# A change to a kernel

A Trainium2 kernel in Tile for eight cores. Each change is traced through the code before it is run; then its result is given, and at the end why.

## The reference

~~~python
import numpy as np
import jax
import jax.numpy as jnp
def _softmax(x, axis=-1):
    return jax.nn.softmax(x, axis=axis)
def _gelu(x):
    return jax.nn.gelu(x, approximate=True)
def _silu(x):
    return jax.nn.silu(x)
def _sigmoid(x):
    return jax.nn.sigmoid(x)
def _layernorm(x, axis=-1, eps=1e-5):
    m = jnp.mean(x, axis=axis, keepdims=True)
    v = jnp.var(x, axis=axis, keepdims=True)
    return (x - m) / jnp.sqrt(v + eps)
def _scatter_add(tgt, idx, src, axis=0):
    return tgt.at[idx].add(src)
def _segment_sum(src, seg, n):
    return jax.ops.segment_sum(src, seg, n)
kernel_name = 'mk_adj_preln_d1_adj_512_c73bf2'
def setup_float32(seed: int = 0):
    np.random.seed(seed)
    _w = jnp.asarray
    def _rec_inputs():
        import jax
        import jax.numpy as jnp
        _gk = jax.random.key(0)
        x = -0.0002928 + 1 * jax.random.normal(jax.random.fold_in(_gk, 1), (16, 1024, 512), jnp.float32)
        _w = (1.0 + jnp.arange(1024, dtype=jnp.float32)) ** -0.5
        _w = _w / _w.mean()
        _pij = jnp.clip(0.0078125 * _w[:, None] * _w[None, :], 0.0, 1.0)
        _a = jax.random.uniform(jax.random.fold_in(_gk, 2), (1024, 1024)) < _pij
        _a = jnp.logical_or(_a, jnp.eye(1024, dtype=bool))
        _af = _a.astype(jnp.float32)
        adj = _af
        return x, adj
    x, adj = _rec_inputs()
    def _L0_gnn_setup():
        import jax, jax.numpy as jnp
        import numpy as np
        B, N, D = (4, 2048, 512)
        H, HD = (8, 64)
        key = jax.random.key(0)
        ks = jax.random.split(key, 6)
        x = jax.random.normal(ks[0], (B, N, D), dtype=jnp.float32)
        adj = (jax.random.uniform(ks[1], (N, N)) < 0.1).astype(jnp.float32)
        adj = jnp.maximum(adj, jnp.eye(N, dtype=jnp.float32))
        s = 0.02
        Wq = jax.random.normal(ks[2], (D, H * HD), dtype=jnp.float32) * s
        Wk = jax.random.normal(ks[3], (D, H * HD), dtype=jnp.float32) * s
        Wv = jax.random.normal(ks[4], (D, H * HD), dtype=jnp.float32) * s
        bq = jnp.zeros((H * HD,), dtype=jnp.float32)
        bk = jnp.zeros((H * HD,), dtype=jnp.float32)
        bv = jnp.zeros((H * HD,), dtype=jnp.float32)
        return {'x': x, 'adj': adj, 'Wq': Wq, 'bq': bq, 'Wk': Wk, 'bk': bk, 'Wv': Wv, 'bv': bv}
    _L0_gnn_all = _L0_gnn_setup()
    _L0_gnn_in = {k: v for k, v in _L0_gnn_all.items() if k in ('Wq', 'bq', 'Wk', 'bk', 'Wv', 'bv', )}
    del _L0_gnn_all
    return {
        "x": x,
        "adj": adj,
        "L0_gnn_Wq": _L0_gnn_in["Wq"],
        "L0_gnn_bq": _L0_gnn_in["bq"],
        "L0_gnn_Wk": _L0_gnn_in["Wk"],
        "L0_gnn_bk": _L0_gnn_in["bk"],
        "L0_gnn_Wv": _L0_gnn_in["Wv"],
        "L0_gnn_bv": _L0_gnn_in["bv"],
    }
def reference_float32(x, adj, L0_gnn_Wq, L0_gnn_bq, L0_gnn_Wk, L0_gnn_bk, L0_gnn_Wv, L0_gnn_bv):
    import jax
    import jax.numpy as jnp
    def _L0_gnn_ref(x, adj, Wq, bq, Wk, bk, Wv, bv):
        import jax, jax.numpy as jnp
        import numpy as np
        B, N, D = (4, 2048, 512)
        H, HD = (8, 64)
        b, n, _ = x.shape
        q = (x @ Wq + bq).reshape(b, n, H, HD)
        k = (x @ Wk + bk).reshape(b, n, H, HD)
        v = (x @ Wv + bv).reshape(b, n, H, HD)
        scores = jnp.einsum('bihd,bjhd->bhij', q, k) / jnp.sqrt(jnp.float32(HD))
        mask = jnp.where(adj == 0, jnp.float32(-1000000000.0), jnp.float32(0.0))
        scores = scores + mask[None, None, :, :]
        weights = jax.nn.softmax(scores, axis=-1)
        out = jnp.einsum('bhij,bjhd->bihd', weights, v)
        return out.reshape(b, n, H * HD)
    h = jnp.maximum(_layernorm(x, axis=-1), 0.0)
    x = x + _L0_gnn_ref(h, adj, L0_gnn_Wq, L0_gnn_bq, L0_gnn_Wk, L0_gnn_bk, L0_gnn_Wv, L0_gnn_bv)
    return x
_drawn_inputs = setup_float32
def setup_float32(seed=0):
    import zlib
    import numpy as np
    out = dict(_drawn_inputs(seed))
    spreads = {'L0_gnn_bq': (0.0, 0.8), 'L0_gnn_bk': (0.0, 0.8), 'L0_gnn_bv': (0.0, 0.1)}
    factors = {'L0_gnn_Wq': 7.476, 'L0_gnn_Wk': 6.99}
    for name, (base, spread) in spreads.items():
        noise = np.random.default_rng([zlib.crc32(name.encode()), seed]).standard_normal(out[name].shape)
        drawn = base * np.exp(spread * noise) if base else spread * noise
        out[name] = jnp.asarray(drawn.astype(out[name].dtype))
    for name, factor in factors.items():
        out[name] = (out[name] * factor).astype(out[name].dtype)
    return out
def setup_inputs():
    return {k: jnp.asarray(v).astype(jnp.bfloat16) for k, v in setup_float32(0).items()}
def reference(**inputs):
    out = reference_float32(**{k: v.astype(jnp.float32) for k, v in inputs.items()})
    return jax.tree.map(lambda v: v.astype(jnp.bfloat16), out)
~~~

## The kernel

This version passes the check below.

~~~python
import concourse.bass as bass
import concourse.tile as tile
from concourse import mybir
from concourse.masks import make_identity
from concourse.libnrt import PhysicalAddress, get_dma_mask_from_physical, logical_to_physical_core_id
ACT = mybir.ActivationFunctionType
ALU = mybir.AluOpType
BF = mybir.dt.bfloat16
F32 = mybir.dt.float32
ET = mybir.EngineType
def input_shard_spec():
    return {}
def kernel(tc, ins, outs):
    nc = tc.nc
    units = [(0, hp, qh * 512, 512) for hp in range(4) for qh in range(2)]
    units += [(1, hp, qh * 512, 512) for qh in range(2) for hp in (0, 1)]
    units += [(1, 2, 0, 512), (1, 3, 0, 256), (1, 3, 256, 256)]
    units += [(1, hp, q0, 256) for q0 in (512, 768) for hp in (2, 3)]
    steps = [(u, i) for u, unit in enumerate(units) for i in range(unit[3] // 128)]
    first_step = [steps.index((u, 0)) for u in range(len(units))]
    pieces = [
        (0, range(0, 8), 0, 256),
        (0, range(0, 8), 256, 256),
        (1, range(0, 4), 0, 256),
        (1, range(4, 8), 0, 256),
        (1, range(0, 2), 256, 256),
        (1, range(2, 4), 256, 256),
        (1, range(4, 6), 256, 256),
        (1, range(6, 7), 256, 256),
        (1, range(7, 8), 256, 256),
    ]
    place = []
    for b, hp, q0, qn in units:
        own = range(q0 // 128, (q0 + qn) // 128)
        hits = []
        for c, (pb, ts, c0, cn) in enumerate(pieces):
            both = [t for t in own if t in ts]
            if pb == b and both and c0 <= hp * 128 < c0 + cn:
                hits.append((c, both[0] - own[0], len(both), both[0] - ts[0], hp * 128 - c0))
        place.append(hits)
    order = [(c, u) for u, hits in enumerate(place) for c, *_ in hits]
    opens = {c: min(u for d, u in order if d == c) for c in range(len(pieces))}
    closes = {c: max(u for d, u in order if d == c) for c in range(len(pieces))}
    with tc.sbuf_pool(name="flags", bufs=1) as fp:
        flags = fp.tile([128, 8], F32, name="flags")
        need = fp.tile([1, 1], mybir.dt.int32, name="need")
        fast_path(tc, ins, outs, units, steps, first_step, pieces, place, opens, closes, flags, need)
        bad = nc.values_load(need[0:1, 0:1], min_val=0, max_val=1)
        with tc.If(bad != 0):
            exact_path(tc, ins, outs)
def fast_path(tc, ins, outs, units, steps, first_step, pieces, place, opens, closes, flags, need):
    nc = tc.nc
    x, adj = ins["x"], ins["adj"]
    wq, wk, wv = ins["L0_gnn_Wq"], ins["L0_gnn_Wk"], ins["L0_gnn_Wv"]
    bq, bk, bv = ins["L0_gnn_bq"], ins["L0_gnn_bk"], ins["L0_gnn_bv"]
    out = outs[0]
    G, npieces = len(steps), len(pieces)
    with (
        tc.sbuf_pool(name="const", bufs=1) as cp,
        tc.sbuf_pool(name="work", bufs=1) as wp,
        tc.psum_pool(name="ps", bufs=1) as pp,
    ):
        lands = [
            nc.dram_tensor(f"land{c}", [8, 128, len(ts) * cn], BF, kind="Internal")[:]
            for c, (_, ts, _, cn) in enumerate(pieces[:4])
        ]
        xs = cp.tile([128, 16, 512], BF, name="xs")
        wq_s = cp.tile([128, 4, 512], BF, name="wq_s")
        wk_s = cp.tile([128, 4, 512], BF, name="wk_s")
        wv_s = cp.tile([128, 4, 512], BF, name="wv_s")
        bqk = cp.tile([128, 2, 4], BF, name="bqk")
        bv_s = cp.tile([128, 512], BF, name="bv_s")
        ident = cp.tile([128, 128], BF, name="ident")
        neghalf = cp.tile([128, 4], F32, name="neghalf")
        bqk32 = cp.tile([128, 2, 4], F32, name="bqk32")
        hT = [cp.tile([128, 8, 4, 128], BF, name=f"hT{b}") for b in range(2)]
        hn0 = cp.tile([128, 8, 512], BF, name="hn0")
        hn1 = cp.tile([128, 8, 512], BF, name="hn1")
        land4 = cp.tile([128, 8, 512], BF, name="land4")
        QT = [cp.tile([128, 4, 1024], BF, name=f"QT{b}") for b in range(2)]
        KT = [cp.tile([128, 4, 1024], BF, name=f"KT{b}") for b in range(2)]
        V = [cp.tile([128, 8, 8, 65], BF, name=f"V{b}") for b in range(2)]
        maskT = cp.tile([128, 8, 1024], BF, name="maskT")
        sum_all = cp.tile([128, 128], F32, name="sum_all")
        mv = cp.tile([128, 16, 2], F32, name="mv")
        rstd = cp.tile([128, 16], F32, name="rstd")
        lands = [a.rearrange("r p f -> p r f") for a in lands]
        lands += [land4[:], hT[0][:].rearrange("p t d q -> p t (d q)"), hn1[:]]
        lands += [hn0[:, 4 * k : 4 * k + 4, :].rearrange("p t (h f) -> p (t h) f", h=2) for k in range(2)]
        wqv = wq.rearrange("(k p) n -> p k n", p=128)
        for arm in tc.SwitchCoreId([ET.SP]):
            rank = arm.logical % 8
            xv = x.rearrange("b (t p) d -> p (b t) d", p=128)[:, rank * 16 : rank * 16 + 16, :]
            for t in range(4):
                nc.sync.dma_start(out=xs[:, t, :], in_=xv[:, t, :])
            nc.sync.dma_start(out=wq_s[:], in_=wqv)
            nc.sync.dma_start(out=wk_s[:], in_=wk.rearrange("(k p) n -> p k n", p=128))
            nc.sync.dma_start(out=xs[:, 4:6, :], in_=xv[:, 4:6, :])
            nc.sync.dma_start(out=xs[:, 6:8, :], in_=xv[:, 6:8, :])
            nc.sync.dma_start(out=wv_s[:], in_=wv.rearrange("(k p) n -> p k n", p=128))
            for t in range(8, 16, 4):
                nc.sync.dma_start(out=xs[:, t : t + 4, :], in_=xv[:, t : t + 4, :])
        nc.sync.dma_start_transpose(out=maskT[:, :, 0:512], in_=adj[0:512, :])
        nc.sync.dma_start_transpose(out=maskT[:, :, 512:1024], in_=adj[512:1024, :])
        warm = cp.tile([128, 512], BF, name="warm")
        nc.vector.memset(warm[:], 0.0)
        nc.vector.memset(flags[:], 1.0)
        with tc.manual_schedule(engines={ET.Pool}):
            make_identity(nc, ident[:])
            nc.gpsimd.memset(neghalf[:], -0.5)
            with nc.allow_non_contiguous_dma("bias"):
                nc.gpsimd.dma_start(out=bqk[:, 0, :], in_=bq.rearrange("(h p) -> p h", p=128))
                nc.gpsimd.dma_start(out=bqk[:, 1, :], in_=bk.rearrange("(h p) -> p h", p=128))
        def ln_stats(ts):
            sts = []
            for n, t in enumerate(ts):
                st = wp.tile([128, 6], F32, name="st", bufs=4)
                sts.append(st)
                nc.vector.bn_stats(out=st[:], in_=xs[:, t, :])
                if n:
                    nc.vector.bn_aggr(out=mv[:, t - 1, :], in_=sts[n - 1][:])
            nc.vector.bn_aggr(out=mv[:, ts[-1], :], in_=sts[-1][:])
        def ln_rstd(ts):
            r, n = rstd[:, ts[0] : ts[-1] + 1], len(ts)
            nc.gpsimd.tensor_scalar(
                out=r, in0=mv[:, ts[0] : ts[-1] + 1, 1], scalar1=1e-5, scalar2=1.0, op0=ALU.add, op1=ALU.mult
            )
            nc.gpsimd.tensor_tensor(out=r, in0=r, in1=neghalf[:, :n], op=ALU.pow)
        def psum(tag, shape, dt):
            return pp.tile(shape, dt, name="f_" + tag, tag="S" if tag == "S" else "FP", bufs=3 if tag == "S" else 2)
        def ln_norm(t, hn):
            nc.vector.tensor_scalar(
                out=hn, in0=xs[:, t, :], scalar1=mv[:, t, 0:1], scalar2=rstd[:, t : t + 1],
                op0=ALU.subtract, op1=ALU.mult,
            )
        def ln_turn(tag, t, hn, eng):
            ps = psum(tag, [128, 4, 128], BF)
            for d in range(4):
                nc.tensor.transpose(ps[:, d, :], hn[:, d * 128 : (d + 1) * 128], ident[:])
            relu(hT[0][:, t, :, :], ps[:], eng)
        def relu(dst, src, eng):
            if eng:
                nc.scalar.activation(dst, src, ACT.Relu)
            else:
                nc.vector.tensor_scalar(out=dst, in0=src, scalar1=0.0, scalar2=None, op0=ALU.max)
        def qk_tile(ps, which, t):
            w = wq_s if which == 0 else wk_s
            for d in range(4):
                nc.tensor.matmul(
                    ps[:, t * 128 : (t + 1) * 128], lhsT=w[:, d, 0:128], rhs=hT[0][:, t, d, :],
                    start=(t == 0 and d == 0), stop=(t == 3 and d == 3), skip_group_check=True,
                )
        def mask_ne(half, k0, n):
            m = maskT[:, k0 : k0 + n, half * 512 : (half + 1) * 512]
            nc.vector.tensor_scalar(out=m, in0=m, scalar1=0.0, scalar2=None, op0=ALU.not_equal)
        def bias_residual(t):
            nc.gpsimd.tensor_tensor(out=xs[:, t, :], in0=xs[:, t, :], in1=bv_s[:], op=ALU.add)
        def f_qk(tag, b, which, hp, half, eng=0):
            w = wq_s if which == 0 else wk_s
            ps = psum(tag, [128, 512], F32)
            for d in range(4):
                nc.tensor.matmul(
                    ps[:], lhsT=w[:, d, hp * 128 : (hp + 1) * 128], rhs=hT[b][:, 4 * half : 4 * half + 4, d, :],
                    start=(d == 0), stop=(d == 3),
                )
                if d == 1:
                    yield
            qk_out(ps, b, which, hp, half, eng)
        def qk_out(ps, b, which, hp, half, eng):
            dsl = (QT[b] if which == 0 else KT[b])[:, hp, half * 512 : (half + 1) * 512]
            if eng:
                nc.scalar.activation(dsl, ps[:], ACT.Identity, bias=bqk32[:, which, hp : hp + 1])
            else:
                nc.vector.tensor_scalar(
                    out=dsl, in0=ps[:], scalar1=bqk32[:, which, hp : hp + 1], scalar2=None, op0=ALU.add
                )
        def v_mms(ps, b, kt, ds=range(4)):
            for d in ds:
                nc.tensor.matmul(ps, lhsT=hT[b][:, kt, d, :], rhs=wv_s[:, d, :], start=(d == 0), stop=(d == 3))
        def v_out(ps, b, kt, eng):
            src = ps.rearrange("p (h d) -> p h d", h=8)
            if eng:
                nc.scalar.activation(V[b][:, kt, :, 0:64], src, ACT.Copy)
            else:
                nc.vector.tensor_copy(V[b][:, kt, :, 0:64], src)
        def f_v(tag, b, kt, eng=0):
            ps = psum(tag, [128, 512], F32)
            v_mms(ps[:], b, kt, (0, 1))
            yield
            v_mms(ps[:], b, kt, (2, 3))
            v_out(ps[:], b, kt, eng)
        P, pvt = {}, {}
        def s_step(g, between=None):
            u, i = steps[g]
            b, hp, q0, qn = units[u]
            P[(u, i)] = wp.tile([128, 2, 2, 512], BF, name="P", bufs=13)
            tiles = []
            n = 512 // qn
            for r in range(2):
                ps = psum("S", [128, 2, 512], F32)
                for k in range(n):
                    kt = (2 * i + r) * n + k
                    for j in range(2):
                        nc.tensor.matmul(
                            ps[:, j, k * qn : (k + 1) * qn],
                            lhsT=KT[b][64 * j : 64 * j + 64, hp, kt * 128 : (kt + 1) * 128],
                            rhs=QT[b][64 * j : 64 * j + 64, hp, q0 : q0 + qn],
                            start=(k == 0), stop=(k == n - 1), skip_group_check=True,
                        )
                tiles.append(ps)
                if between and not r:
                    between()
            return tiles
        def exp_step(g, tiles, r):
            nc.scalar.activation(P[steps[g]][:, r, :, :], tiles[r][:], ACT.Exp, scale=0.125)
        def mask_half(g, r, rows=slice(0, 256), heads=range(2), eng=None):
            u, i = steps[g]
            b, hp, q0, qn = units[u]
            k0, n = (2 * i + r) * 2, rows.stop - rows.start
            h0, nh = heads[0], len(heads)
            m = maskT[:, k0 : k0 + 2, q0 + rows.start : q0 + rows.stop].unsqueeze(1).broadcast_to([128, nh, 2, n])
            p = P[(u, i)][:, r, h0 : h0 + nh].rearrange("p j (k q) -> p j k q", k=2)[:, :, :, rows]
            (eng or nc.vector).tensor_tensor(out=p, in0=p, in1=m, op=ALU.mult)
        def mask_step(g, rs=(0, 2)):
            u, i = steps[g]
            b, hp, q0, qn = units[u]
            Pt = P[(u, i)]
            if qn == 512:
                m = maskT[:, 2 * i + rs[0] : 2 * i + rs[1], q0 : q0 + qn].unsqueeze(2)
                p = Pt[:, rs[0] : rs[1]]
                nc.vector.tensor_tensor(
                    out=p, in0=p, in1=m.broadcast_to([128, rs[1] - rs[0], 2, 512]), op=ALU.mult
                )
                return
            if g == G - 1:
                mask_half(g, 0)
                for k in range(2):
                    mask_half(g, 1, slice(128 * k, 128 * k + 128))
            elif g >= G - 6:
                mask_half(g, 0)
                mask_half(g, 1, heads=[0])
                mask_half(g, 1, heads=[1], eng=nc.gpsimd)
            else:
                mask_half(g, 0)
                mask_half(g, 1)
        def pv_step(n, tag):
            u, i = steps[n]
            b, hp, q0, qn = units[u]
            if qn == 512:
                j, half = divmod(i, 2)
                work = [(kt, j) for kt in range(4 * half, 4 * half + 4)]
                begin, end = half == 0, half == 1
            else:
                work = [(kt, j) for kt in range(4 * i, 4 * i + 4) for j in range(2)]
                begin, end = i == 0, i == 1
            if u == len(units) - 1:
                if begin:
                    pvt[u] = [psum("S", [128, 2, 65], F32) for _ in range(2)]
                for qt in range(2):
                    for m, (kt, j) in enumerate(work):
                        nc.tensor.matmul(
                            pvt[u][qt][:, j, :],
                            lhsT=P[(u, kt // 4)][:, kt // 2 % 2, j, kt % 2 * 256 + qt * 128 : kt % 2 * 256 + (qt + 1) * 128],
                            rhs=V[b][:, kt, 2 * hp + j, :], start=(begin and m == 0), stop=(end and m == len(work) - 1),
                            skip_group_check=True,
                        )
                    if end:
                        last_half(pvt[u][qt], qt)
                return
            if begin:
                pvt[u] = psum(tag, [128, 4, 65], F32)
            pv, w, nq = pvt[u], 512 // qn, qn // 128
            for m, (kt, j) in enumerate(work):
                Pt, r, k = P[(u, kt // (2 * w))], kt // w % 2, kt % w
                for qt in range(nq):
                    nc.tensor.matmul(
                        pv[:, qt if w == 1 else j * nq + qt, :],
                        lhsT=Pt[:, r, j, k * qn + qt * 128 : k * qn + (qt + 1) * 128],
                        rhs=V[b][:, kt, 2 * hp + j, :],
                        start=(begin and m == 0 and qt == 0), stop=(end and m == len(work) - 1 and qt == nq - 1),
                        skip_group_check=True,
                    )
            if end:
                epilogue(u, j if qn == 512 else None)
        tmps, stages, nrec = {}, {}, [0]
        def epilogue(u, j):
            b, hp, q0, qn = units[u]
            pv, nq = pvt[u], qn // 128
            if not j:
                tmps[u] = wp.tile([128, nq, 128], BF, name=f"tmp{nq}", bufs=2)
            tmp = tmps[u]
            sums = sum_all[:, nrec[0] : nrec[0] + 4]
            nrec[0] += 4
            nc.vector.tensor_scalar(out=sums, in0=pv[:, :, 64], scalar1=2.0**-110, scalar2=None, op0=ALU.max)
            rec = wp.tile([128, 4], F32, name="rec", bufs=2)
            nc.vector.reciprocal(out=rec[:], in_=sums)
            dst = tmp[:].rearrange("p t (j d) -> p j t d", j=2) if j is None else tmp[:, :, 64 * j : 64 * j + 64]
            src, rb = pv[:, :, 0:64], rec[:].unsqueeze(2).broadcast_to([128, 4, 64])
            if j is None:
                src, rb = (a.rearrange("p (j t) d -> p j t d", j=2) for a in (src, rb))
            nc.vector.tensor_tensor(out=dst, in0=src, in1=rb, op=ALU.mult)
            if j != 0:
                t0 = b * 8 + q0 // 128
                for c, r0, n, s0, c0 in place[u]:
                    nc.gpsimd.tensor_tensor(
                        out=stage(u, c)[:, s0 : s0 + n, c0 : c0 + 128], in0=tmp[:, r0 : r0 + n, :],
                        in1=xs[:, t0 + r0 : t0 + r0 + n, hp * 128 : (hp + 1) * 128], op=ALU.add,
                    )
                    if u == closes[c]:
                        send(c)
        def stage(u, c):
            if u == opens[c]:
                _, ts, _, cn = pieces[c]
                stages[c] = wp.tile([128, len(ts), cn], BF, name=f"stg{len(ts)}", bufs=3 if len(ts) == 2 else 2)
            return stages[c]
        def last_half(pv, k):
            b, hp, q0, _ = units[-1]
            c, r0, _, _, c0 = place[-1][k]
            sums = sum_all[:, nrec[0] : nrec[0] + 2]
            nrec[0] += 2
            nc.vector.tensor_scalar(out=sums, in0=pv[:, :, 64], scalar1=2.0**-110, scalar2=None, op0=ALU.max)
            rec = wp.tile([128, 2], F32, name="rec2", bufs=2)
            nc.vector.reciprocal(out=rec[:], in_=sums)
            t, d0 = b * 8 + q0 // 128 + r0, hp * 128
            for j in range(2):
                nc.vector.scalar_tensor_tensor(
                    out=stages[c][:, 0, c0 + 64 * j : c0 + 64 * j + 64], in0=pv[:, j, 0:64], scalar=rec[:, j : j + 1],
                    in1=xs[:, t, d0 + 64 * j : d0 + 64 * j + 64], op0=ALU.mult, op1=ALU.add,
                )
            send(c)
        outv = out.rearrange("(r b) (t p) d -> p r b t d", b=2, p=128)
        def engines8(ps, pd):
            mask = get_dma_mask_from_physical(ps, pd)
            picked = [e for e in range(16) if mask >> e & 1][-8:]
            return sum(1 << e for e in picked)
        def send(c):
            b, ts, c0, cn = pieces[c]
            n = len(ts)
            cols = slice(c0, c0 + cn)
            last = c == npieces - 1
            for arm in tc.SwitchCoreId([ET.Pool, ET.SP] + ([ET.Activation] if last else [])):
                rank = arm.logical % 8
                if rank == 0:
                    if c == 0:
                        cc.wait_entry_barrier(synchronizes=lands + [flags[:]])
                    nc.sync.dma_start(out=outv[:, 0, b, ts[0] : ts[-1] + 1, cols], in_=stages[c][:])
                    cc.wait_inc(cc.sems[c], 56, acquire=[lands[c]])
                    landv = lands[c].rearrange("p r (t d) -> p r t d", t=n)
                    for t in range(n):
                        (nc.scalar if last and t % 2 else nc.sync).dma_start(
                            out=outv[:, 1:8, b, ts[t], cols], in_=landv[:, 1:8, t, :]
                        )
                else:
                    dst = logical_to_physical_core_id(arm.logical - rank, arm.node_id_4, trn_type="TRN2")
                    pa = PhysicalAddress.from_phys(dst, node_id=arm.node_id_4)
                    cc.remote_dma(
                        lands[c][:, rank, :], stages[c][:].rearrange("p t d -> p (t d)"), remote_sem=cc.sems[c],
                        pid=pa.pnc, routing_id=pa.rid, dma_engine_mask=engines8(arm.pa.phys, dst),
                    )
        proj, seen = [], set()
        for u, (b, hp, q0, qn) in enumerate(units):
            g0, qh = first_step[u], q0 // 512
            for key, due in (((b, 0, hp, qh), g0 - 1), ((b, 1, hp, 0), g0 - 1), ((b, 1, hp, 1), g0 + (1 if qn == 512 else 0))):
                if key not in seen and u:
                    proj.append((due, f_qk) + key)
                seen.add(key)
        proj.insert(0, (1, f_qk, 0, 1, 0, 1))
        for b in range(2):
            for kt in range(0 if b else 2, 8):
                proj.append((32 * b + 7.5 + (0.7 if kt > 3 else 0), f_v, b, kt))
        proj.sort(key=lambda p: p[0])
        proj = proj[1:]
        plan = {g: [[], []] for g in range(G + 3)}
        nf = 1
        for g in range(2, G):
            want = 3 * (g - 1) if g <= 8 else 21 + 1.52 * (g - 8) if g <= 40 else 69.64 + 1.1 * (g - 40)
            if g <= 8:
                take = max(0, int(want) - nf)
            elif nf % 2:
                take = 1
            else:
                take = 2 if want >= nf + 1.5 else int(want >= nf + 0.5)
            take = min(take, 2 * len(proj) - nf)
            plan[g][0] += range(nf, nf + take)
            nf += take
        for n in range(G):
            plan[n + 8 - sum(n >= m for m in (33, 39, 45, 51, 57, 59))][1].append(n)
        active = [None]
        on_act = set()
        for g in range(2, G):
            for n in plan[g][0]:
                if n % 2 and (n // 2 % 2 or 9 <= g < 18):
                    on_act.add(n // 2)
        def do_fill(g, n):
            _, fn, *args = proj[n // 2]
            if n % 2 == 0:
                tag = "PV" if g < 8 and n // 2 % 2 else "F"
                active[0] = fn(tag, *args, int(n // 2 in on_act))
                next(active[0])
            else:
                for _ in active[0]:
                    pass
        def do_pv(n):
            pv_step(n, "F" if n >= G - 8 and steps[n][0] % 2 else "PV")
        def safe(dst, c0, c1):
            r = sum_all[:, c0:c1]
            lo = wp.tile([128, c1 - c0], F32, name=f"lo{c0}")
            nc.vector.tensor_scalar(out=lo[:], in0=r, scalar1=2.0**-100, scalar2=None, op0=ALU.is_ge)
            nc.vector.scalar_tensor_tensor(out=lo[:], in0=r, scalar=2.0**100, in1=lo[:], op0=ALU.is_le, op1=ALU.mult)
            nc.vector.tensor_reduce(out=dst, in_=lo[:], axis=mybir.AxisListType.X, op=ALU.min)
        def whole(gen):
            for _ in gen:
                pass
        def bn(t):
            st = wp.tile([128, 6], F32, name="st", bufs=4)
            nc.vector.bn_stats(out=st[:], in_=xs[:, t, :])
            return st
        def aggr(t, st):
            nc.vector.bn_aggr(out=mv[:, t, :], in_=st[:])
        with tc.manual_schedule(engines={ET.PE, ET.Activation, ET.DVE, ET.Pool}):
            wps = psum("F", [128, 512], F32)
            for n in range(13):
                nc.tensor.matmul(wps[:], lhsT=warm[:, 0:128], rhs=warm[:], start=True, stop=True)
            ln_stats([0, 1])
            ln_stats([2, 3])
            ln_rstd([0, 1])
            ln_rstd([2, 3])
            nc.gpsimd.tensor_copy(bqk32[:], bqk[:])
            nc.gpsimd.dma_start(out=bv_s[:], in_=bv.rearrange("(o n) -> o n", o=1).broadcast_to([128, 512]))
            hns = [hn0[:, t, :] for t in range(8)]
            for t in range(4):
                ln_norm(t, hns[t])
            qps = psum("F", [128, 512], F32)
            kps = psum("PV", [128, 512], F32)
            for t in range(3):
                ln_turn("S", t, hns[t], int(t < 2))
            qk_tile(qps, 0, 0)
            qk_tile(kps, 1, 0)
            ln_turn("S", 3, hns[3], 0)
            for t in range(1, 4):
                qk_tile(qps, 0, t)
                qk_tile(kps, 1, t)
            ln_stats([4])
            qk_out(qps, 0, 0, 0, 0, 0)
            qk_out(kps, 0, 1, 0, 0, 1)
            ln_stats([5])
            ln_rstd([4, 5])
            ln_stats([6, 7])
            ln_rstd([6, 7])
            for b in range(2):
                nc.gpsimd.memset(V[b][:, :, :, 64:65], 1.0)
            tiles = s_step(0)
            for r in range(2):
                exp_step(0, tiles, r)
            tiles = s_step(1, lambda: whole(f_v("F", 0, 0, 1)))
            exp_step(1, tiles, 0)
            whole(f_v("PV", 0, 1, 1))
            exp_step(1, tiles, 1)
            def turn2(tag, t):
                ps = psum(tag, [128, 2, 4, 128], BF)
                for r in range(2):
                    for d in range(4):
                        nc.tensor.transpose(ps[:, r, d, :], hns[t + r][:, d * 128 : (d + 1) * 128], ident[:])
                return ps
            for t in range(4, 8):
                ln_norm(t, hns[t])
            ps45 = turn2("F", 4)
            ps67 = turn2("S", 6)
            relu(hT[0][:, 4:6, :, :], ps45[:], 0)
            relu(hT[0][:, 6:8, :, :], ps67[:], 0)
            kps = psum("F", [128, 512], F32)
            for t in (4, 6):
                for d in range(4):
                    nc.tensor.matmul(
                        kps[:, (t - 4) * 128 : (t - 2) * 128], lhsT=wk_s[:, d, 0:128], rhs=hT[0][:, t : t + 2, d, :],
                        start=(t == 4 and d == 0), stop=(t == 6 and d == 3), skip_group_check=True,
                    )
            qk_out(kps, 0, 1, 0, 1, 0)
            do_fill(2, 0)
            cc, masked = None, 0
            for g in range(2, G + 1):
                fills, pvs = plan[g]
                if g < G:
                    tiles = s_step(g)
                    exp_step(g, tiles, 0)
                odd = bool(fills) and fills[0] % 2 == 1
                if g <= 8:
                    first = fills[:1]
                else:
                    first = fills if odd or len(fills) == 2 else []
                early = g >= 50
                if odd:
                    if early:
                        mask_step(g - 1)
                    do_fill(g, first[0])
                if g < G:
                    exp_step(g, tiles, 1)
                if not odd:
                    if early and g < G:
                        mask_step(g - 1)
                    for n in first:
                        do_fill(g, n)
                if g == G - 1:
                    mask_step(g)
                for n in pvs:
                    do_pv(n)
                for n in fills[len(first) :]:
                    do_fill(g, n)
                lag = min(3.5, (g - 2) / 2, max(0, 3.5 - (g - 19) / 6))
                goal = int(2 * (g - lag))
                while not early and masked < goal:
                    n, r = divmod(masked, 2)
                    if not r and n in (0, first_step[1]):
                        mask_ne(int(n > 0), 0, 8)
                    whole_step = not r and goal > masked + 1
                    mask_step(n, (0, 2) if whole_step else (r, r + 1))
                    masked += 2 if whole_step else 1
                if g == 2:
                    for t in range(4):
                        bias_residual(t)
                stats_at = (4, 5, 7, 8, 10, 11, 13, 14)
                if g in stats_at:
                    t = 8 + stats_at.index(g)
                    ln_stats([t])
                    if t % 2:
                        ln_rstd([t - 1, t])
                if g in (7, 8, 10, 11):
                    bias_residual(4 + (7, 8, 10, 11).index(g))
                if g in (6, 9, 12, 15):
                    for t in (2 * (g // 3) + 4, 2 * (g // 3) + 5):
                        ln_norm(t, hn1[:, t - 8, :])
                    for t in (2 * (g // 3) + 4, 2 * (g // 3) + 5):
                        h = hn1[:, t - 8, :]
                        nc.gpsimd.tensor_scalar(out=h, in0=h, scalar1=0.0, scalar2=None, op0=ALU.max)
                if g in (9, 15):
                    t0 = 4 if g > 9 else 0
                    nc.sync.dma_start_transpose(
                        out=hT[1][:, t0 : t0 + 4, :, :].rearrange("p t d q -> p (t d) q"),
                        in_=hn1[:, t0 : t0 + 4, :].rearrange("p t d -> p (t d)"),
                    )
                if 16 <= g < 24:
                    bias_residual(g - 8)
                if g == 21:
                    ctx = tc.collective(replica_groups=[list(range(8))], shared_outs=lands + [flags[:]], sems=npieces + 1)
                    cc = ctx.__enter__()
            flags_mine = cp.tile([128, 2], F32, name="flags_mine")
            for g in range(G + 1, G + 3):
                for n in plan[g][1]:
                    do_pv(n)
                if g == G + 1:
                    safe(flags_mine[:, 0:1], 0, 120)
            safe(flags_mine[:, 1:2], 120, 128)
            mine = cp.tile([128, 1], F32, name="mine")
            nc.vector.tensor_tensor(out=mine[:], in0=flags_mine[:, 0:1], in1=flags_mine[:, 1:2], op=ALU.mult)
            for arm in tc.SwitchCoreId([ET.Pool]):
                rank = arm.logical % 8
                if rank == 0:
                    cc.wait_inc(cc.sems[npieces], 56, acquire=[flags[:]])
                    nc.gpsimd.tensor_copy(flags[:, 0:1], mine[:])
                else:
                    dst = logical_to_physical_core_id(arm.logical - rank, arm.node_id_4, trn_type="TRN2")
                    pa = PhysicalAddress.from_phys(dst, node_id=arm.node_id_4)
                    cc.remote_dma(
                        flags[:, rank : rank + 1], mine[:], remote_sem=cc.sems[npieces],
                        pid=pa.pnc, routing_id=pa.rid, dma_engine_mask=engines8(arm.pa.phys, dst),
                    )
            worst = cp.tile([128, 1], F32, name="worst")
            nc.vector.tensor_reduce(out=worst[:], in_=flags[:], axis=mybir.AxisListType.X, op=ALU.min)
            ones = cp.tile([128, 1], F32, name="ones")
            nc.vector.memset(ones[:], 1.0)
            nps = psum("F", [1, 1], F32)
            nc.tensor.matmul(nps[:], lhsT=worst[:], rhs=ones[:], start=True, stop=True)
            nc.vector.tensor_scalar(out=need[:], in0=nps[:], scalar1=127.5, scalar2=None, op0=ALU.is_lt)
        ctx.__exit__(None, None, None)
def exact_path(tc, ins, outs):
    nc = tc.nc
    x, adj, out = ins["x"], ins["adj"], outs[0]
    with (
        tc.sbuf_pool(name="ex", bufs=1) as cp,
        tc.sbuf_pool(name="ew", bufs=2) as wp,
        tc.psum_pool(name="ep", bufs=1) as pp,
    ):
        ident = cp.tile([128, 128], F32, name="eident")
        make_identity(nc, ident[:])
        identb = cp.tile([128, 128], BF, name="eidentb")
        nc.vector.tensor_copy(identb[:], ident[:])
        neghalf = cp.tile([128, 8], F32, name="eneghalf")
        nc.vector.memset(neghalf[:], -0.5)
        w, bias = [], []
        for k in "qkv":
            wb = cp.tile([128, 4, 512], BF, name=f"ewb{k}")
            nc.sync.dma_start(out=wb[:], in_=ins[f"L0_gnn_W{k}"].rearrange("(k p) n -> p k n", p=128))
            wf = cp.tile([128, 4, 512], F32, name=f"ew{k}")
            nc.vector.tensor_copy(wf[:], wb[:])
            w.append(wf)
            bb = cp.tile([128, 512], BF, name=f"eb{k}")
            nc.sync.dma_start(
                out=bb[:], in_=ins[f"L0_gnn_b{k}"].rearrange("(o n) -> o n", o=1).broadcast_to([128, 512])
            )
            bias.append(bb)
        adj_s = cp.tile([128, 8, 1024], BF, name="eadj")
        nc.sync.dma_start(out=adj_s[:], in_=adj.rearrange("(t p) k -> p t k", p=128))
        hidden = cp.tile([128, 8, 1024], F32, name="ehidden")
        nc.vector.tensor_scalar(
            out=hidden[:], in0=adj_s[:], scalar1=0.0, scalar2=-1.0e9, op0=ALU.is_equal, op1=ALU.mult
        )
        with tc.For_i(0, 16, 1) as b:
            xb = cp.tile([128, 8, 512], BF, name="exb")
            xd = x[bass.ds(b, 1), :, :].rearrange("o (t p) d -> p (o t) d", p=128)
            od = out[bass.ds(b, 1), :, :].rearrange("o (t p) d -> p (o t) d", p=128)
            nc.sync.dma_start(out=xb[:], in_=xd)
            hT = cp.tile([128, 4, 128], F32, name="ehT")
            QKT = [cp.tile([128, 4, 1024], F32, name=f"eT{i}") for i in range(2)]
            V = cp.tile([128, 8, 512], BF, name="eV")
            res = cp.tile([128, 8, 512], BF, name="eres")
            def flip(src, dst):
                ps = pp.tile([128, 4, 128], F32, name="etp")
                for d in range(4):
                    nc.tensor.transpose(ps[:, d, :], src[:, d * 128 : (d + 1) * 128], ident[:])
                nc.vector.tensor_copy(dst, ps[:])
            def row(a, t):
                return a[:, bass.ds(t, 1), :].rearrange("p o d -> p (o d)")
            with tc.For_i(0, 8, 1) as t:
                xt = row(xb, t)
                st = wp.tile([128, 6], F32, name="est")
                mv = wp.tile([128, 2], F32, name="emv")
                nc.vector.bn_stats(out=st[:], in_=xt)
                nc.vector.bn_aggr(out=mv[:], in_=st[:])
                r = wp.tile([128, 1], F32, name="er")
                nc.gpsimd.tensor_scalar(out=r[:], in0=mv[:, 1:2], scalar1=1e-5, scalar2=1.0, op0=ALU.add, op1=ALU.mult)
                nc.gpsimd.tensor_tensor(out=r[:], in0=r[:], in1=neghalf[:, 0:1], op=ALU.pow)
                h = wp.tile([128, 512], F32, name="eh")
                nc.vector.tensor_scalar(
                    out=h[:], in0=xt, scalar1=mv[:, 0:1], scalar2=r[:], op0=ALU.subtract, op1=ALU.mult
                )
                nc.vector.tensor_scalar(out=h[:], in0=h[:], scalar1=0.0, scalar2=None, op0=ALU.max)
                flip(h, hT[:])
                for i in range(3):
                    ps = pp.tile([128, 512], F32, name="eps")
                    for d in range(4):
                        nc.tensor.matmul(ps[:], lhsT=hT[:, d, :], rhs=w[i][:, d, :], start=(d == 0), stop=(d == 3))
                    if i == 2:
                        nc.vector.tensor_tensor(out=row(V, t), in0=ps[:], in1=bias[i][:], op=ALU.add)
                    else:
                        y = wp.tile([128, 512], F32, name="ey")
                        nc.vector.tensor_tensor(out=y[:], in0=ps[:], in1=bias[i][:], op=ALU.add)
                        flip(y, QKT[i][:, :, bass.ds(t * 128, 128)])
            with tc.For_i(0, 8, 1) as t:
                hid, xt, res_t = row(hidden, t), row(xb, t), row(res, t)
                with tc.For_i(0, 4, 1) as hp:
                    qh = wp.tile([128, 128], F32, name="eqh")
                    nc.vector.tensor_copy(qh[:], QKT[0][:, bass.ds(hp, 1), bass.ds(t * 128, 128)].rearrange("p o q -> p (o q)"))
                    kh = wp.tile([128, 1024], F32, name="ekh")
                    nc.vector.tensor_copy(kh[:], row(QKT[1], hp))
                    for j in range(2):
                        rows, cols = slice(64 * j, 64 * j + 64), bass.ds(hp * 128 + 64 * j, 64)
                        ps = pp.tile([128, 2, 512], F32, name="esc")
                        for half in range(2):
                            nc.tensor.matmul(
                                ps[:, half, :], lhsT=qh[rows, :], rhs=kh[rows, half * 512 : (half + 1) * 512],
                                start=True, stop=True,
                            )
                        sc = wp.tile([128, 1024], F32, name="es")
                        nc.vector.scalar_tensor_tensor(
                            out=sc[:], in0=ps[:].rearrange("p a b -> p (a b)"), scalar=0.125, in1=hid,
                            op0=ALU.mult, op1=ALU.add,
                        )
                        m = wp.tile([128, 1], F32, name="em")
                        nc.vector.tensor_reduce(out=m[:], in_=sc[:], axis=mybir.AxisListType.X, op=ALU.max)
                        nc.vector.tensor_scalar(out=m[:], in0=m[:], scalar1=-1.0, scalar2=None, op0=ALU.mult)
                        p = wp.tile([128, 1024], BF, name="ep")
                        total = wp.tile([128, 1], F32, name="etot")
                        nc.scalar.activation(p[:], sc[:], ACT.Exp, bias=m[:], accum_out=total[:])
                        pT = wp.tile([128, 8, 128], BF, name="epT")
                        pps = pp.tile([128, 8, 128], BF, name="epp")
                        for k in range(8):
                            nc.tensor.transpose(pps[:, k, :], p[:, k * 128 : (k + 1) * 128], identb[:])
                        nc.vector.tensor_copy(pT[:], pps[:])
                        ops = pp.tile([128, 64], F32, name="eo")
                        for k in range(8):
                            nc.tensor.matmul(ops[:], lhsT=pT[:, k, :], rhs=V[:, k, cols], start=(k == 0), stop=(k == 7))
                        nc.vector.reciprocal(out=total[:], in_=total[:])
                        nc.vector.scalar_tensor_tensor(
                            out=res_t[:, cols], in0=ops[:], scalar=total[:, 0:1], in1=xt[:, cols],
                            op0=ALU.mult, op1=ALU.add,
                        )
            nc.sync.dma_start(out=od, in_=res[:])
~~~

## The check

Each version is built for the chip and then run in the instruction-level simulator with its race detector on. The run must end, and the outputs must be finite and agree with the reference within bounds. A version can fail by a data race, a semaphore race, a deadlock, NaN or inf, wrong values, a read of memory that it has not written, or a refusal by the build. The simulator fills memory that was never written with NaN and refuses most reads of bytes that still belong to an earlier tile. Tile gives a tile its slot at its first write; tiles of one tag take their slots in the order in which the code first writes them, while other ready work may be reordered; a deadlock over slots is found when the kernel is built.

## Change 1, to the kernel above

~~~diff
--- before.py
+++ after.py
@@ -373,7 +373,7 @@
         plan = {g: [[], []] for g in range(G + 3)}
         nf = 1
         for g in range(2, G):
-            want = 3 * (g - 1) if g <= 8 else 21 + 1.52 * (g - 8) if g <= 40 else 69.64 + 1.1 * (g - 40)
+            want = 3 * (g - 1) - (g > 7) if g <= 8 else 21 + 1.52 * (g - 8) if g <= 40 else 69.64 + 1.1 * (g - 40)
             if g <= 8:
                 take = max(0, int(want) - nf)
             elif nf % 2:
@@ -389,7 +389,7 @@
         on_act = set()
         for g in range(2, G):
             for n in plan[g][0]:
-                if n % 2 and (n // 2 % 2 or 9 <= g < 18):
+                if n % 2 and n // 2 % 2:
                     on_act.add(n // 2)
         def do_fill(g, n):
             _, fn, *args = proj[n // 2]
@@ -506,7 +506,7 @@
                     do_pv(n)
                 for n in fills[len(first) :]:
                     do_fill(g, n)
-                lag = min(3.5, (g - 2) / 2, max(0, 3.5 - (g - 19) / 6))
+                lag = min(5, (g - 2) / 2, max(0, 5 - (g - 19) / 6))
                 goal = int(2 * (g - lag))
                 while not early and masked < goal:
                     n, r = divmod(masked, 2)
~~~

### Trace

1. The diff, in order.
 - Hunk 1 lowers `want` at g = 8 from 21 to 20. It touches the placement of fills and the PSUM tag "FP".
 - Hunk 2 drops `9 <= g < 18` from `on_act`. Some PSUM evacuations into QT, KT and V move from Activation to DVE.
 - Hunk 3 raises the mask lag from 3.5 to 5. It touches the issue position of `mask_step` on the P tiles (tag P, 13 slots) relative to the PV matmuls.

2. Hunk 1, by hand. At g = 7, `want` is 18 and `nf` becomes 18. At g = 8, `take` is 20 - 18 = 2, so fills 18 and 19 are placed and `nf` is 20. At g = 9, `nf` is even and `want` is 22.52, which is at least 21.5, so fills 20 and 21 are placed and `nf` is 22. Formerly g = 8 took 18 to 20 and g = 9 took only 21, also ending at 22. Later g are unchanged.
 Does anything now arrive too late? After `proj[1:]` the order is Q hp0 half 1, Q hp1, K hp1 half 0, V2 to V7 (indices 3 to 8), K hp1 half 1 (index 9), Q hp1 half 1 (index 10). Index 10 is fills 20 and 21, complete in g = 9; its first reader is unit 3, whose first step is 12. Index 9 ends in g = 8 and is read for kt = 4 in step 10. Closed by those numbers.

3. Generator pairing: at g = 8, `first = fills[:1]` runs 18, and 19 runs after the PVs. At g = 9, `len(fills) == 2` runs 20, then 21. Each generator is started, then exhausted, before the next starts, so `active[0]` is never overwritten half-used.

4. Hunk 2: even indices whose second half falls in g = 9 to 17 now take `eng` = 0. `qk_out` then uses a DVE `tensor_scalar` from PSUM with one PSUM tensor input and a [128,1] fp32 SBUF scalar, writing bf16 to SBUF; `v_out` would use `tensor_copy`. The Trainium skill allows VectorE to read PSUM and limits it to one PSUM tensor input, which holds here. `bqk32` is written before the loop by the Pool copy. Legal and initialised.

5. Hunk 3: are masks still issued before the PV matmuls that read them? In each iteration `for n in pvs: do_pv(n)` precedes `while not early and masked < goal`. PV at g therefore sees only masks traced up to iteration g - 1.
 For `qn == 512`, `j, half = divmod(i, 2)`, with kt from 4·half to 4·half + 3, and the tile read is `P[(u, kt // 2)]` since w = 1. So i = 1 reads tiles i = 2 and i = 3: step n needs masks through n + 2, that is `masked >= 2*(n + 3)`.

6. First trip: n = 1 is planned at g = 9 and needs 8. At g = 8 the lag is min(5, 3, 6.83) = 3 and the goal is 10. It holds.

7. Next unit: unit 1 has steps 4 to 7. n = 5 is planned at 5 + 8 = 13 and needs steps 6 and 7 masked, so 16. At g = 12 the lag is min(5, 5, 6.17) = 5 and the goal is int(2·7) = 14, so only steps 0 to 6 are masked. With the old lag 3.5 the goal was 17. In g = 13 the PV matmul of n = 5 therefore reads `P[(1, 3)]` after its exp (g = 7) but before its mask. The mask is traced later in g = 13, once the goal is 16.

8. Could this be a race or a hang instead? The tile history orders exp before PV, and the later in-place multiply after PV as a write after read; the bytes are written and owned. On `P[(1, 3)]` PV waits only on exp and V, so no cycle is visible. Slot reuse: the last read of a unit's first tile is at its own step + 10, and the 13th successor is written at + 13. The result is ordered but stale.

9. Middle and late trips: n = 9 at g = 17 needs 24 and has 22 after g = 16. n = 13 at g = 21 needs 32; g = 20 gives int(30.33) = 30. n = 17 at g = 25 needs 40; g = 24 gives 39. n = 21 at g = 29 needs 48; g = 28 with lag 3.5 gives 49 and holds. So several units are hit.

10. Size of the error: for unit 1, head 0, keys 768 to 1023 enter both numerator and the ones-column sum unmasked. The adjacency is sparse there, so up to 256 keys join a softmax that should have few. Could `need` route to the exact path? `safe` rejects sums outside 2^-100 to 2^100; these finite exp sums are larger but far from that bound at the scale of these weights, and an ordinary sum stays accepted.

11. Forecast: hunks 1 and 2 close. Hunk 3 deterministically lets PV consume unmasked probabilities in batch 0, giving finite outputs with wrong attention rows, with no earlier race or stall found.

Verdict before the run: it gives wrong values (chance of passing: 3 in 100).

### Result

The version gave wrong values.

~~~text
AssertionError: relative error 9.424059e-02 > 2e-2
assert 0.09424059468008303 < 0.02
~~~

## Trying a fix

Step 7 of the trace already found this fault: with lag 5 the PV matmul of n = 5 reads `P[(1, 3)]` before its mask. The message's relative error, 9.42e-02 against the bound 2e-2, is that finite but wrong softmax. A repair can bound `goal` by the next iteration's PV reads.

~~~diff
--- before.py
+++ after.py
@@ -508,5 +508,6 @@
                     do_fill(g, n)
                 lag = min(5, (g - 2) / 2, max(0, 5 - (g - 19) / 6))
-                goal = int(2 * (g - lag))
+                due = [2 * (n + (3 if steps[n][1] == 1 else 2)) for n in plan[g + 1][1]]
+                goal = max([int(2 * (g - lag))] + due)
                 while not early and masked < goal:
                     n, r = divmod(masked, 2)
~~~

The floor makes `goal` 16, 24, 32 and 40 at g = 12, 16, 20 and 24, just what n = 5, 9, 13 and 17 need. Each stays at or below the old goal, so every exp is already issued and no new order of slots arises. Elsewhere lag 5 stands, and g = 49 still reaches 98 before the early masks begin. What remains is a fault of the moved fills or evacuations that the wrong values hid; their slots count out at two. Chance of passing: 91 in 100.

The patched version passed the check.

The run confirms the cause: with hunks 1 and 2 and lag 5 kept, the floor alone brought the values within bounds. It cures the fault. It binds only after g = 12, 16, 20 and 24, by 2, 2, 2 and 1 half-steps, and gives up that much of the delay. For 256-column units `n + 3` asks more than is read, but never binds. Hunks 1 and 2 were not tested alone; the patched version was not run on a chip.

## Why change 1 failed

The rule comes from the code: before g = 50 `for n in pvs: do_pv(n)` is issued ahead of `while not early and masked < goal`, so `goal` at g − 1 must cover every tile that the PVs of g read, later steps' tiles included. The original lag of 3.5 left 17, 25, 33 and 42 half-steps where 16, 24, 32 and 40 are needed.

A chip would be harmed too: the wrong order is in the instruction stream itself.

The trace in hindsight. Steps 5 to 7 decided it, and the recount confirms step 9's 22, 30, 39 and 49 and step 2's 20 and 22. Two statements are too wide, without effect on the verdict. Step 1 says that hunk 2 also moves evacuations into V: the even indices finished in g = 9 to 17 are 10, 12, 14 and 16, all Q or K projections, so only QT and KT are concerned. Step 5 speaks of each iteration, but from g = 50 `mask_step(g - 1)` is issued before the PVs.

Step 10 rested partly on a guess about the scale of the sums, "an ordinary sum stays accepted". The result settles it: wrong output reached the comparison, so the exact path did not rewrite it. The result also settles step 8's doubt about a race or a stall. The patched version keeps hunks 1 and 2 of the change, which supports steps 2 to 4.

To carry over. When a change delays an in-place mask relative to the matmuls that consume the tile, compute for each consumer the mask count it needs, including tiles of later steps, against the count issued before it. A dependency tracker keeps the issued order and does not report a mask that comes too late.
